# A change to a kernel

A Trainium2 kernel in Tile. Each change is traced through the code before it is run; then its result is given, and at the end why.

## The inputs

From the reference program:

~~~python
kernel_name = 'mk_adj_preln_d2_adj_128_641b36'
def setup_inputs(seed: int = 0):
    np.random.seed(seed)
    _w = jnp.asarray
    def _rec_inputs():
        import jax
        import jax.numpy as jnp
        _gk = jax.random.key(seed)
        x = -0.003407 + 1.001 * jax.random.normal(jax.random.fold_in(_gk, 1), (3327, 128), jnp.float32)
        _a = jax.random.bernoulli(jax.random.fold_in(_gk, 2), 0.00961827, (3327, 3327))
        _a = jnp.logical_or(_a, jnp.swapaxes(_a, -1, -2))
        _a = jnp.logical_or(_a, jnp.eye(3327, dtype=bool))
        _af = _a.astype(jnp.float32)
        _af = _af * jax.random.uniform(jax.random.fold_in(_gk, 3), (3327, 3327), jnp.float32, 0.05, 1)
        adj = _af
        return x, adj
    x, adj = _rec_inputs()
    def _L0_gnn_setup():
        import jax, jax.numpy as jnp
        import numpy as np
        N = 1024
        IN_DIM = 128
        OUT_DIM = 128
        HEADS = 4
        def _gatv2_head(x, A_shape, w1, w2, a, Wlin):
            x1 = x @ w1
            x2 = x @ w2
            E = jax.nn.leaky_relu(x1[:, None, :] + x2[None, :, :], negative_slope=0.01)
            s = E @ a
            s = jnp.tanh(s / 8.0) * 8.0
            s = jnp.exp(s) * A_shape
            s = s / jnp.sum(s, axis=-1, keepdims=True)
            out = s @ x @ Wlin.T
            return jax.nn.leaky_relu(out, negative_slope=0.01)
        key = jax.random.key(seed)
        ks = jax.random.split(key, 7)
        x = jax.random.normal(ks[0], (N, IN_DIM), dtype=jnp.float32)
        A_shape = jax.random.uniform(ks[1], (N, N), dtype=jnp.float32)
        w1 = jax.random.normal(ks[2], (HEADS, IN_DIM, OUT_DIM), dtype=jnp.float32)
        w2 = jax.random.normal(ks[3], (HEADS, IN_DIM, OUT_DIM), dtype=jnp.float32)
        a = jax.random.normal(ks[4], (HEADS, OUT_DIM), dtype=jnp.float32)
        Wlin = jax.random.normal(ks[5], (HEADS, OUT_DIM, IN_DIM), dtype=jnp.float32) * (1.0 / np.sqrt(IN_DIM))
        w = jax.random.normal(ks[6], (OUT_DIM * HEADS, OUT_DIM), dtype=jnp.float32)
        return {'x': x, 'A_shape': A_shape, 'w1': w1, 'w2': w2, 'a': a, 'Wlin': Wlin, 'w': w}
    _L0_gnn_all = _L0_gnn_setup()
    _L0_gnn_in = {k: v for k, v in _L0_gnn_all.items() if k in ('w1', 'w2', 'a', 'Wlin', 'w', )}
    del _L0_gnn_all
    def _L1_gnn_setup():
        import jax, jax.numpy as jnp
        import numpy as np
        N = 8192
        IN_DIM = 128
        OUT_DIM = 128
        EDGE_P = 0.002
        key = jax.random.key(seed)
        k1, k2, k3, k4 = jax.random.split(key, 4)
        H = jax.random.normal(k1, (N, IN_DIM), dtype=jnp.float32)
        A = (jax.random.uniform(k2, (N, N)) < EDGE_P).astype(jnp.float32)
        limit = np.sqrt(6.0 / (IN_DIM + OUT_DIM)).astype(np.float32)
        W = jax.random.uniform(k3, (OUT_DIM, IN_DIM), minval=-limit, maxval=limit, dtype=jnp.float32)
        bound = 1.0 / np.sqrt(IN_DIM)
        b = jax.random.uniform(k4, (OUT_DIM,), minval=-bound, maxval=bound, dtype=jnp.float32)
        return {'H': H, 'A': A, 'W': W, 'b': b}
    _L1_gnn_all = _L1_gnn_setup()
    _L1_gnn_in = {k: v for k, v in _L1_gnn_all.items() if k in ('W', 'b', )}
    del _L1_gnn_all
    return {
        "x": x,
        "adj": adj,
        "L0_gnn_w1": _L0_gnn_in["w1"],
        "L0_gnn_w2": _L0_gnn_in["w2"],
        "L0_gnn_a": _L0_gnn_in["a"],
        "L0_gnn_Wlin": _L0_gnn_in["Wlin"],
        "L0_gnn_w": _L0_gnn_in["w"],
        "L1_gnn_W": _L1_gnn_in["W"],
        "L1_gnn_b": _L1_gnn_in["b"],
    }
~~~

## The kernel

This version passes the check below. Parts that the changes do not touch are left out, as marked.

~~~python
from contextlib import ExitStack
import concourse.bass as bass
import concourse.tile as tile
from concourse import mybir
from concourse.bass import ds
from concourse.masks import make_identity
from concourse._compat import with_exitstack
F32 = mybir.dt.float32
AF = mybir.ActivationFunctionType
OP = mybir.AluOpType
AX = mybir.AxisListType
PSUM = bass.MemoryType.PSUM
P = 128
SLOPE = 0.01
CAP = 8.0
EPS = 1e-5
BANK = 512
def _inv_sqrt(nc, pool, out, v):
    shape = list(v.shape)
    root = pool.tile(shape, F32, name="is_root")
    nc.scalar.activation(root, v, AF.Sqrt)
    r = pool.tile(shape, F32, name="is_r")
    nc.vector.reciprocal(r, root)
    q = pool.tile(shape, F32, name="is_q")
    nc.vector.tensor_mul(q, r, r)
    nc.vector.tensor_mul(q, q, v)
    nc.vector.tensor_scalar(q, q, -0.5, 1.5, op0=OP.mult, op1=OP.add)
    nc.vector.tensor_mul(out, r, q)
def _norm_relu(nc, pool, out, x):
    _, nb, d = x.shape
    big = [P, nb, d]
    tot = pool.tile([P, nb], F32, name="ln_tot")
    nc.vector.tensor_reduce(tot, x, AX.X, OP.add)
    mean = pool.tile([P, nb], F32, name="ln_mean")
    nc.vector.tensor_scalar(mean, tot, 1.0 / d, None, op0=OP.mult)
    nc.vector.tensor_sub(out, x, mean[:, :, None].to_broadcast(big))
    sq = pool.tile(big, F32, name="ln_sq")
    nc.scalar.activation(sq, out, AF.Square)
    sqs = pool.tile([P, nb], F32, name="ln_sqs")
    nc.vector.tensor_reduce(sqs, sq, AX.X, OP.add)
    var = pool.tile([P, nb], F32, name="ln_var")
    nc.vector.tensor_scalar(var, sqs, 1.0 / d, EPS, op0=OP.mult, op1=OP.add)
    rstd = pool.tile([P, nb], F32, name="ln_rstd")
    _inv_sqrt(nc, pool, rstd, var)
    nc.vector.scalar_tensor_tensor(out, out, 0.0, rstd[:, :, None].to_broadcast(big), op0=OP.max, op1=OP.mult)
from collections import deque
from functools import partial
SLOTS = 32
EXTRA = 40
HALF = 64
OVT = 3
ROW = 720
COLS = 709
WIDE = 712
FEAT = 64
PROJ = 197
WORK = 133
def _dense_layer0(tc, nc, x, adj, w1, w2, a, wlin, w, x_sb, ident):
    NP, D = x.shape
    H = w1.shape[0]
    NB = NP // P
    BIG = [P, NB, D]
    parts, at = [], 0
# ... lines 64 to 68 left out
    for lo in range(0, NB, 13):
        hi = min(NB, lo + 13)
        nc.sync.dma_start(x_sb[:, lo:hi, :], x_v[:, lo:hi, :])
    with ExitStack() as l0:
        res = l0.enter_context(tc.tile_pool(name="d_res", bufs=1))
        h_sb = res.tile(BIG, F32, name="d_h")
        hT = res.tile([P, NP], F32, name="d_hT")
        x2T = res.tile([P, H, NP], F32, name="d_x2T")
        w1_sb = res.tile([P, H, D], F32, name="d_w1")
        wlinT = res.tile([P, H, D], F32, name="d_wlinT")
        w_sb = res.tile([P, H, D], F32, name="d_w")
        aT = res.tile([P, H], F32, name="d_aT")
        lin = res.tile([P, H, P], F32, name="d_lin")
        sel = res.tile([P, H, 63], F32, name="d_sel")
        nc.scalar.dma_start(w1_sb, w1.rearrange("h k d -> k h d"))
        nc.scalar.dma_start(w_sb, w.rearrange("(h k) d -> k h d", k=P))
        with tc.tile_pool(name="d_pre", bufs=1) as pre, tc.tile_pool(
            name="d_pre_ps", bufs=4, space=PSUM
        ) as pre_ps:
            w2_sb = pre.tile([P, H, D], F32, name="d_w2")
            nc.scalar.dma_start(w2_sb, w2.rearrange("h k d -> k h d"))
            wlin_sb = pre.tile([P, H, D], F32, name="d_wlin")
            nc.scalar.dma_start(wlin_sb, wlin.rearrange("h o d -> o h d"))
            a_sb = pre.tile([H, D], F32, name="d_a")
            nc.scalar.dma_start(a_sb, a)
            pt = pre_ps.tile([P, H, P], F32, name="d_pre_t")
# ... lines 95 to 97 left out
            pt = pre_ps.tile([P, H, P], F32, name="d_pre_t")
# ... lines 99 to 104 left out
            for b0 in range(0, NB, 4):
                n = min(4, NB - b0)
                pt = pre_ps.tile([P, 4, P], F32, name="d_pre_t")
# ... lines 108 to 110 left out
                for h in range(H):
                    px = pre_ps.tile([P, BANK], F32, name="d_pre_x")
                    nc.tensor.matmul(px[:, :n * P], w2_sb[:, h, :], hT[:, b0 * P:(b0 + n) * P], start=True, stop=True)
                    nc.scalar.copy(x2T[:, h, b0 * P:(b0 + n) * P], px[:, :n * P])
        blk = l0.enter_context(tc.tile_pool(name="d_blk", bufs=1))
        rpool = l0.enter_context(tc.tile_pool(name="d_rpool", bufs=4))
        spool = l0.enter_context(tc.tile_pool(name="d_spool", bufs=2))
        tpool = l0.enter_context(tc.tile_pool(name="d_tpool", bufs=2))
        ps_sc = l0.enter_context(tc.tile_pool(name="d_ps_sc", bufs=2, space=PSUM))
        ps_tr = l0.enter_context(tc.tile_pool(name="d_ps_tr", bufs=1, space=PSUM))
        ps_acc = l0.enter_context(tc.tile_pool(name="d_ps_acc", bufs=1, space=PSUM))
        x_flat = x_sb.rearrange("p b d -> p (b d)")
        with tc.For_i(0, NB, 1) as ib:
            adjb = blk.tile([P, NP], F32, name="d_adjb")
            nc.sync.dma_start(adjb, adj[ds(ib * P, P), :])
            hTb = blk.tile([P, P], F32, name="d_hTb")
            nc.vector.tensor_copy(hTb, hT[:, ds(ib * P, P)])
            pu = ps_tr.tile([P, H, P], F32, name="d_tr")
            for h in range(H):
                nc.tensor.matmul(pu[:, h, :], w1_sb[:, h, :], hTb, start=True, stop=True)
            x1T = blk.tile([P, H, P], F32, name="d_x1T")
            nc.vector.tensor_copy(x1T, pu)
            pp = ps_acc.tile([P, P], F32, name="d_acc")
            for h in range(H):
                nc.tensor.matmul(pp[:, h:h + 1], x1T[:, h, :], aT[:, h:h + 1], start=True, stop=True)
            bias = blk.tile([P, H], F32, name="d_bias")
            nc.vector.tensor_scalar(bias, pp[:, :H], SLOPE / CAP, None, op0=OP.mult)
            outT = blk.tile([P, H, P], F32, name="d_outT")
            for h in range(H):
                s = spool.tile([P, NP], F32, name="d_s")
                for c0, width in parts:
                    chunks = [(o, min(BANK, width - o)) for o in range(0, width, BANK)]
                    ps = ps_sc.tile([P, 3, BANK], F32, name="d_ps")
                    for c, (o, n) in enumerate(chunks):
                        nc.tensor.matmul(ps[:, c, :n], lin[:, h, :], x2T[:, h, c0 + o:c0 + o + n], start=True, stop=False)
                    for m in range(32):
                        rs = []
                        for g in range(4):
                            r = rpool.tile([P, 3 * BANK - 256], F32, name="d_r")
# ... lines 150 to 169 left out
                tot = tpool.tile([P, 1], F32, name="d_tot")
                nc.vector.scalar_tensor_tensor(s, s, 1.0, adjb, op0=OP.mult, op1=OP.mult, accum_out=tot)
                inv = tpool.tile([P, 1], F32, name="d_inv")
                nc.vector.reciprocal(inv, tot)
                pa = ps_acc.tile([P, P], F32, name="d_acc")
                for j0 in range(0, NB, 4):
                    n = min(4, NB - j0)
                    pt = ps_tr.tile([P, 4, P], F32, name="d_tr")
                    for k in range(n):
                        nc.tensor.transpose(pt[:, k, :], s[:, (j0 + k) * P:(j0 + k + 1) * P], ident)
                    sT = tpool.tile([P, 4, P], F32, name="d_sT")
# ... lines 181 to 183 left out
                aggT = tpool.tile([P, P], F32, name="d_aggT")
                nc.vector.tensor_copy(aggT, pa)
                po = ps_tr.tile([P, 4, P], F32, name="d_tr")
                nc.tensor.matmul(po[:, 0, :], aggT, wlinT[:, h, :], start=True, stop=True)
                o1 = tpool.tile([P, P], F32, name="d_o1")
                nc.vector.tensor_scalar(o1, po[:, 0, :], inv, None, op0=OP.mult)
                o2 = tpool.tile([P, P], F32, name="d_o2")
                nc.vector.scalar_tensor_tensor(o2, o1, SLOPE, o1, op0=OP.mult, op1=OP.max)
                pq = ps_tr.tile([P, 4, P], F32, name="d_tr")
                nc.tensor.transpose(pq[:, 0, :], o2, ident)
                nc.vector.tensor_copy(outT[:, h, :], pq[:, 0, :])
            py = ps_acc.tile([P, P], F32, name="d_acc")
# ... lines 196 to 198 left out
def _sparse_layers(tc, nc, x, adj, w1, w2, a, wlin, w, gw, gb, gb_sb, gwT, x_sb, dinv, flag, ident, out):
    NP, D = x.shape
    H = w1.shape[0]
    NB = NP // P
    BIG = [P, NB, D]
    SEG = NP // 64
    NT = 32
    NG = 9
    WT = 8
    NW = NT // WT
    LATE = 1
    with ExitStack() as l0:
        res = l0.enter_context(tc.tile_pool(name="res", bufs=1))
        dram = l0.enter_context(tc.tile_pool(name="dram", bufs=1, space=bass.MemoryType.DRAM))
        tables = [dram.tile([NP + 1, ROW], F32, name=f"table{k}") for k in range(2)]
        hT_d = dram.tile([P, NP], F32, name="hT_d")
        xn_d = dram.tile([NP, D], F32, name="xn_d")
        part1_d = dram.tile([D, NP], F32, name="part1_d")
        part2_d = dram.tile([D, NP], F32, name="part2_d")
        NS = -(-NB // 4)
        AT_d = dram.tile([NS * NP, 4 * P], F32, name="AT_d")
        w1_sb = res.tile([P, H, D], F32, name="w1_sb")
        wlinT = res.tile([P, H, D], F32, name="wlinT")
        w_sb = res.tile([P, H, D], F32, name="w_sb")
        sel = res.tile([P, H, 63], F32, name="sel")
        p_all = res.tile([P, NB, 2 * H], F32, name="p_all")
        code = res.tile([P, NP], mybir.dt.uint16, name="code")
        epos = res.tile([P, 2 * OVT], F32, name="epos")
        tmask = res.tile([P, 16], F32, name="tmask")
        modsel = res.tile([P, P], F32, name="modsel")
        qmask = res.tile([P, 8], F32, name="qmask")
        hoff = res.tile([P, 2], F32, name="hoff")
        lower = res.tile([P, P], F32, name="lower")
        first = res.tile([P, 16], F32, name="first")
        rowid = res.tile([P, 1], F32, name="rowid")
        pa = l0.enter_context(tc.tile_pool(name="pa", bufs=1))
        pb = l0.enter_context(tc.tile_pool(name="pb", bufs=2))
        pat = l0.enter_context(tc.tile_pool(name="pat", bufs=4))
        ph = l0.enter_context(tc.tile_pool(name="ph", bufs=2))
        pr = l0.enter_context(tc.tile_pool(name="pr", bufs=2))
        pv = l0.enter_context(tc.tile_pool(name="pv", bufs=1))
        pe_ = l0.enter_context(tc.tile_pool(name="pe", bufs=1))
        ps_tr = l0.enter_context(tc.tile_pool(name="ps_tr", bufs=2, space=PSUM))
        ps_z = l0.enter_context(tc.tile_pool(name="ps_z", bufs=2, space=PSUM))
        ps_s = l0.enter_context(tc.tile_pool(name="ps_s", bufs=1, space=PSUM))
        ps_a = l0.enter_context(tc.tile_pool(name="ps_a", bufs=1, space=PSUM))
        ones = pv.tile([P, D], F32, name="xn")
        nc.vector.memset(ones, 1.0)
        nc.vector.memset(flag, 0.0)
        nc.gpsimd.iota(code, [[-1, NP]], base=NP, channel_multiplier=0, allow_small_or_imprecise_dtypes=True)
        nc.gpsimd.iota(epos, [[-P, 2 * OVT]], base=2 * NP, channel_multiplier=-1, allow_small_or_imprecise_dtypes=True)
        nc.gpsimd.iota(first, [[0, 2], [16, 4], [0, 2]], base=0, channel_multiplier=0, allow_small_or_imprecise_dtypes=True)
        nc.vector.tensor_scalar(first, first, float(NP * ROW), None, op0=OP.add)
        nc.gpsimd.iota(rowid, [[0, 1]], base=0, channel_multiplier=1, allow_small_or_imprecise_dtypes=True)
        nc.vector.tensor_scalar(hoff[:, :1], rowid, float(HALF), float(OVT * P), op0=OP.is_ge, op1=OP.mult)
        nc.vector.tensor_scalar(hoff[:, 1:], hoff[:, :1], float(OVT * P), None, op0=OP.add)
        nc.vector.tensor_scalar(rowid, hoff[:, :1], -HALF / (OVT * P), rowid, op0=OP.mult, op1=OP.add)
        for down in (hoff, rowid):
            nc.vector.tensor_scalar(down, down, -1.0, float(NP), op0=OP.mult, op1=OP.add)
        nc.gpsimd.affine_select(tmask, ones[:, :16], [[-8, 16]], OP.is_ge, 0.0, base=0, channel_multiplier=1)
        nc.gpsimd.affine_select(tmask, tmask, [[8, 16]], OP.is_ge, 0.0, base=7, channel_multiplier=-1)
# ... lines 260 to 265 left out
        def bank():
            return ps_tr.tile([P, 4, P], F32, name="tr").rearrange("p a b -> p (a b)")
        def inv_root(y, v):
            n = v.shape[1]
            yi, vi = y.bitcast(mybir.dt.int32), v.bitcast(mybir.dt.int32)
            nc.vector.tensor_scalar(yi, vi, 1, None, op0=OP.arith_shift_right)
            nc.vector.tensor_scalar(yi, yi, -1.0, float(0x5F3759DF), op0=OP.mult, op1=OP.add)
            yield
            q = pb.tile([P, n], F32, name="q")
            for _ in range(3):
                nc.vector.tensor_mul(q, y, y)
                nc.vector.scalar_tensor_tensor(q, q, -0.5, v, op0=OP.mult, op1=OP.mult)
                nc.vector.scalar_tensor_tensor(y, q, 1.5, y, op0=OP.add, op1=OP.mult)
                yield
        def finished(b):
            return max(0, 4 * (b // 4) - 2)
        def load(b):
            blks[b].adjb = pa.tile([P, NP], F32, name="adjb")
            nc.sync.dma_start(blks[b].adjb, adj[b * P:(b + 1) * P, :])
        def prep(b, k):
            adjb = blks[b].adjb
            csum = pb.tile([P, 4], F32, name="csum")
            deg = pb.tile([P, 1], F32, name="deg")
            yield
            def tables_step(j0):
                n = min(4, NB - j0)
                pt = ps_tr.tile([P, 4, P], F32, name="tr")
                for q in range(n):
                    nc.tensor.transpose(pt[:, q, :], adjb[:, (j0 + q) * P:(j0 + q + 1) * P], ident)
                at = pat.tile([P, 4, P], F32, name="at") if b else blks[0].at[j0 // 4 % 4]
                nc.scalar.copy(at[:, :n, :], pt[:, :n, :])
                at0 = (b // 4) * NP
                eng = nc.scalar if b else nc.sync
                eng.dma_start(AT_d[at0 + j0 * P:at0 + (j0 + n) * P, b % 4 * P:b % 4 * P + P].rearrange("(b p) c -> p b c", p=P),
                                  at[:, :n, :])
                js = range(min(n, finished(b) - j0))
                if len(js):
                    known.append(known_step(j0, js, at))
            def known_step(j0, js, at):
# ... lines 305 to 309 left out
                if j0 == 0:
                    k.part1 = pb.tile([P, P], F32, name="part1", bufs=1)
# ... lines 312 to 317 left out
            def known_on():
                known[:] = [f for f in known if next(f, "end") != "end"]
            SOME = 8 + 4 * 32
            cand = pb.tile([P, 2, SOME + 4 * 32], F32, name="cand", bufs=1)
# ... lines 322 to 329 left out
            for sgm in range(64):
                if sgm % 32 == 0:
                    codes = pa.tile([P, 2, part], mybir.dt.uint16, name="codes")
                    for i in range(2):
                        c0 = (sgm // 16 + i) * part
                        nc.vector.scalar_tensor_tensor(codes[:, i], adjb[:, c0:c0 + part], 0.0, code[:, c0:c0 + part],
                                                       op0=OP.not_equal, op1=OP.mult, accum_out=csum[:, sgm // 16 + i:sgm // 16 + i + 1])
                        yield
                c = sgm // 32
                nc.vector.max(cand[:, c, 8:].rearrange("p (r s) -> p r s", s=32)[:, :, sgm % 32],
                              codes.rearrange("p a b -> p (a b)")[:, sgm % 32 * SEG:(sgm % 32 + 1) * SEG])
                if sgm % 32 == 31:
                    nc.vector.max(cand[:, c, :8], cand[:, c, SOME:])
                if sgm % 4 == 3:
                    yield
# ... lines 345 to 355 left out
            if b:
                k.hTb = pb.tile([P, P], F32, name="hTb")
                nc.sync.dma_start(k.hTb, hT_d[:, b * P:(b + 1) * P])
            hTb = k.hTb
            nc.scalar.activation(adjb, adjb, AF.Copy, accum_out=deg)
            if 0 < b < NB - 1:
                load(b + 1)
            lists = pb.tile([P, 64 + 46], F32, name="lists")
            k.lists = lists
            for c in range(2):
                for r in range(SLOTS // 8):
                    top = lists[:, SLOTS * c + 8 * r:SLOTS * c + 8 * r + 8]
                    nc.vector.max(top, cand[:, c, :SOME])
                    yield
                    nc.vector.match_replace(out=cand[:, c, :SOME], in_to_replace=top, in_values=cand[:, c, :SOME], imm_value=0.0)
                    yield
            lq = pb.tile([P, 4, 8, 16], F32, name="lq", bufs=1)
            nc.vector.tensor_tensor(lq, modsel.rearrange("p (q s) -> p q s", q=8)[:, None].to_broadcast([P, 4, 8, 16]),
                                    lists[:, :64].rearrange("p (c s) -> p c s", c=4)[:, :, None, :].to_broadcast([P, 4, 8, 16]), OP.mult)
            yield
            yield
# ... lines 377 to 381 left out
            idx = pb.tile([P, NW, 16], mybir.dt.int32, name="idx")
            nc.vector.scalar_tensor_tensor(idx, pm[:, :64].rearrange("p (c t) -> p c t", c=4), -float(ROW),
                                           first[:, None, :].to_broadcast([P, NW, 16]), op0=OP.mult, op1=OP.add)
            k.idx = idx
            yield
            flat = cand[:, :, :SOME]
            for r in range(EXTRA // 8):
                top = lists[:, 64 + 8 * r:64 + 8 * r + 8]
                nc.vector.max(top, flat)
                yield
                if r < EXTRA // 8 - 1:
                    nc.vector.match_replace(out=flat, in_to_replace=top, in_values=flat, imm_value=0.0)
                yield
            dv = pb.tile([P, 3], F32, name="dv", bufs=4)
            nc.vector.tensor_scalar(dv[:, 1:2], deg, 1.0, 1e-30, op0=OP.add, op1=OP.max)
            nc.vector.tensor_scalar(dv[:, 2:], deg, 1.0, 0.0, op0=OP.add, op1=OP.is_gt)
            k.dv = dv
            yield
            ext = lists[:, 64:]
            some = pb.tile([P, EXTRA], F32, name="some")
            cnt = pb.tile([P, 1], F32, name="cnt")
# ... lines 403 to 411 left out
            end = pb.tile([P, 1], F32, name="end")
            nc.vector.tensor_sub(end, ext[:, 40:41], cnt)
            yield
            lsum = pb.tile([P, 1], F32, name="lsum")
            nc.vector.tensor_reduce(lsum, lists[:, :64 + EXTRA], AX.X, OP.add)
            miss = pb.tile([P, 1], F32, name="miss")
            nc.vector.tensor_reduce(miss, csum, AX.X, OP.add)
            nc.vector.tensor_tensor(miss, lsum, miss, OP.not_equal)
            nc.vector.tensor_add(flag, flag, miss)
            nc.vector.tensor_tensor(miss, end, hoff[:, 1:], OP.is_lt)
            nc.vector.tensor_add(flag, flag, miss)
            yield
            oi = pb.tile([P, 2 * OVT * P], F32, name="oi")
            nc.vector.tensor_scalar(oi, code[:, :2 * OVT * P], ext[:, 40:41], None, op0=OP.is_le)
            yield
            nc.vector.scalar_tensor_tensor(oi, code[:, :2 * OVT * P], end, oi, op0=OP.is_gt, op1=OP.mult)
            k.oi = oi
            yield
            yield
            yield
            pm = bank()
            ex_ps = pm[:, :2 * OVT * 46].rearrange("p (t c) -> p t c", c=46)
            for t in range(2 * OVT):
                nc.tensor.matmul(ex_ps[:, t, :], oi[:, t * P:(t + 1) * P], ext, start=True, stop=True)
            yield
            ex = pb.tile([P, 2 * OVT, 46], F32, name="ex")
            nc.scalar.copy(ex, ex_ps)
            yield
            rel = pb.tile([P, 2 * OVT], F32, name="rel")
            nc.vector.tensor_sub(rel, epos, ex[:, :, 40])
            big = [P, 2 * OVT, EXTRA]
            hit = pb.tile(big, F32, name="lq", bufs=1)
# ... lines 444 to 446 left out
            hits = pb.tile([P, 2 * OVT], F32, name="hits")
            nc.vector.tensor_reduce(hits, hit, AX.X, OP.add)
            idxo = pb.tile([P, 2, OVT], mybir.dt.int32, name="idxo")
# ... lines 450 to 455 left out
            x1b = pb.tile([P, H * D], F32, name="x1b")
# ... lines 457 to 461 left out
            x1n = pb.tile([P, H, P], F32, name="x1n")
            nc.scalar.activation(x1n, pm[:, :H * P].rearrange("p (h i) -> p h i", h=H), AF.Copy, scale=-1.0)
            pmx = pb.tile([P, 16, H], F32, name="pmx")
# ... lines 465 to 470 left out
            pex = pb.tile([P, 16, H], F32, name="pex")
# ... lines 472 to 474 left out
        def rows_in():
            state["turn"] += 1
            return pgs[state["turn"] % 4].tile([P, WT, WIDE], F32, name="g")
        def gather(b, hb, w):
            k = blks[b]
            tab = tables[hb].rearrange("r (c u) -> (r c) u", u=1)
            if w == NW:
                g, n, at = pe_.tile([P, OVT, WIDE], F32, name="ge"), OVT, k.idxo[:, hb]
            else:
                g, n, at = rows_in(), WT, k.idx[:, w, WT * hb:WT * hb + WT]
            def one(t):
                lo = 16 * (t // 2) if w < NW else 0
                return nc.gpsimd.indirect_dma_start(out=g[:, t, lo:COLS], out_offset=None, in_=tab,
                                                    in_offset=bass.IndirectOffsetOnAxis(ap=at[:, t:t + 1], axis=0))
            queue.extend((k, hb, w, partial(one, t)) for t in range(n))
            k.g[hb, w] = g
        def weights(b, hb):
            assert blks[b].turned
            c0 = b % 4 * P + HALF * hb
            nc.sync.dma_start(tables[hb][:NP, :HALF].rearrange("(p r) c -> p r c", p=P),
                              AT_d[b // 4 * NP:(b // 4 + 1) * NP, c0:c0 + HALF].rearrange("(p r) c -> p r c", p=P))
        def stage_z(k, hb, m, slot):
# ... lines 497 to 500 left out
            for hp in range(2):
                z = ps_z.tile([P, 2, BANK], F32, name="z")
                r = pr.tile([P, 2, BANK], F32, name=f"r{hp}")
# ... lines 504 to 522 left out
        def stage_r(k, hb, m, rs):
            n = 4 * P if m < 8 else OVT * P
            at = m % 2
            if at == 0:
                k.s = ps_s.tile([P, BANK], F32, name="s")
            for h in range(H):
                nc.tensor.matmul(k.s[32 * h:32 * h + 32, :n], sel[:, h, 31 - at:63 - at], rs[h // 2][:, h % 2, :n],
                                 start=(at == 0), stop=(at == 1 or m == 8))
        def finish(k, hb, w):
            g, s = k.g.pop((hb, w)), k.s
            nt, nk, nm = (WT, 4, 2) if w < NW else (OVT, OVT, 1)
            ssb = ph.tile([P, BANK], F32, name="ssb", bufs=1)
            nc.scalar.copy(ssb[:, :nk * P], s[:, :nk * P])
            if w < NW:
                wq = pb.tile([P, WT, 8], F32, name="wq")
# ... lines 538 to 541 left out
            pt = ps_tr.tile([P, 4, P], F32, name="tr")
# ... lines 543 to 545 left out
            sc = pb.tile([P, WT, H], F32, name="sc")
# ... lines 547 to 553 left out
            th = pb.tile([P, WT, H], F32, name="th")
            nc.scalar.activation(th[:, :nt], sc[:, :nt], AF.Tanh, scale=1.0 / CAP)
            pe = pb.tile([P, WT, H], F32, name="pe")
# ... lines 557 to 559 left out
            if w == 0:
                k.ag = ps_a.tile([P, 2, 256], F32, name="ag")
            ag = k.ag
            if w < NW:
                wt = pv.tile([P, WT, H, 8], F32, name="wt", bufs=2)
# ... lines 565 to 577 left out
            am = pb.tile([P, OVT, HALF], F32, name="am", bufs=1)
            wo = pv.tile([P, OVT, 8, H, 8], F32, name="wo")
# ... lines 580 to 595 left out
        def close(k, hb):
            ag, b = k.ag, k.b
            yield
            rec = pv.tile([P, 2], F32, name="rec")
# ... lines 600 to 602 left out
            agn = pv.tile([P, 2, D], F32, name="agn")
# ... lines 604 to 608 left out
            pt = ps_tr.tile([P, 4, P], F32, name="tr")
            for u in range(2):
                nc.tensor.transpose(pt[:, u, :], agn[:, u, :], ident)
            if hb == 0:
                k.agT = pv.tile([P, 16, H, 8], F32, name="agT")
# ... lines 614 to 618 left out
            po = ps_tr.tile([P, 4, P], F32, name="tr")
# ... lines 620 to 622 left out
            outT = pv.tile([P, H, P], F32, name="outT")
# ... lines 624 to 629 left out
            py = ps_tr.tile([P, 4, P], F32, name="tr")
# ... lines 631 to 633 left out
            xn = pv.tile([P, D], F32, name="xn")
            st = pb.tile([P, 1], F32, name="st")
# ... lines 636 to 639 left out
            two = pv.tile([P, 2, D], F32, name="agn")
# ... lines 641 to 645 left out
            pt = ps_tr.tile([P, 4, P], F32, name="tr")
# ... lines 647 to 650 left out
            rs = pb.tile([P, 2], F32, name="rs")
            yield from inv_root(rs, k.dv[:, :2])
            nc.vector.tensor_mul(dinv[:, b:b + 1], rs[:, 1:], k.dv[:, 2:])
            ph1 = ps_tr.tile([P, 4, P], F32, name="tr")
# ... lines 655 to 667 left out
        NCODE = 20
        NLIST = 42
        NPREP = 72
        SLOTP = 6 * 2 * NG
        AHEAD = 0.5
# ... lines 673 to 675 left out
        state = {"slot": 0, "fetched": 0, "g": 4, "ge": 1}
        state["early"], state["turn"] = None, -1
        ends, tails = [], []
        def advance(upto):
            for b in range(NB):
                while done[b] < NPREP and b * NPREP + done[b] < upto:
                    if next(preps[b], "end") == "end":
                        done[b] = NPREP
                    else:
                        done[b] += 1
                        assert done[b] < NPREP
# ... lines 687 to 700 left out
        def allow(kind):
            state[kind] += 1
        def issue():
            queue.popleft()[-1]()
        def trickle():
            while queue:
                issue()
        def arrived(k, hb, w):
            while any(q[0] is k and q[1:3] == (hb, w) for q in queue):
                issue()
        def slot():
            state["slot"] += 1
            t = state["slot"] / SLOTP
            for todo in (tails, ends):
                todo[:] = [f for f in todo if next(f, "end") != "end"]
            advance(NPREP * (1 + t + min(1.0, t) * AHEAD))
            fetch()
            trickle()
            if state["early"] is not None and next(state["early"], "end") == "end":
                state["early"] = None
        PIECE = 11
        PAIR = 2
        BEGUN = 12
        strips = {}
        early = {s: range(finished(4 * s), finished(4 * s) + BEGUN) for s in (1, 2, 3) if finished(4 * s) + BEGUN < NB - 3}
        def columns(v, part):
            at = 0
            while at < len(part):
                s, j = part[at]
                n = 1
                while n < 4 and at + n < len(part) and part[at + n] == (s, j + n):
                    n += 1
                w = min(4, NB - 4 * s) * P
                yield v[:, at:at + n, :w], AT_d[s * NP + j * P:s * NP + (j + n) * P, :w].rearrange("(j p) i -> p j i", p=P)
                at += n
        def strip(part):
            g = rows_in()
            v = g.rearrange("p t c -> p (t c)")[:, :PIECE * 4 * P].rearrange("p (j i) -> p j i", j=PIECE)
            for k, (to, of) in enumerate(columns(v, part)):
                eng = nc.scalar if k % 2 else nc.sync
                eng.dma_start(to, of)
            for at, key in enumerate(part):
                strips[key] = v[:, at]
        def begin():
# ... lines 745 to 748 left out
            thirds = pa.tile([P, NP], F32, name="adjb")[:, :3 * PAIR * BANK].rearrange("p (k j i) -> p k j i", k=3, j=PAIR)
            def bring(k):
                if k < len(pairs):
                    for to, of in columns(thirds[:, k % 3], pairs[k]):
                        nc.sync.dma_start(to, of)
# ... lines 754 to 758 left out
            for i, (s, j) in enumerate(work):
# ... lines 760 to 765 left out
                if j == early[s][-1]:
                    part2 = pv.tile([P, H, P], F32, name="outT").rearrange("p h i -> p (h i)")
# ... lines 768 to 771 left out
        def first_column(s):
            return early[s][-1] + 1 if s in early else finished(4 * s)
        def strip_in(s):
            n = min(4, NB - 4 * s)
            r0 = pr.tile([P, 2, BANK], F32, name="r0").rearrange("p k (b d) -> p k b d", b=4)[:, :, :n]
            r1 = pr.tile([P, 2, BANK], F32, name="r1").rearrange("p k (b d) -> p k b d", b=4)[:, :, :n]
            rows = slice(4 * s * P, (4 * s + n) * P)
            nc.sync.dma_start(r0[:, 0], xn_d[rows, :].rearrange("(b p) d -> p b d", p=P))
            if finished(4 * s):
                nc.sync.dma_start(r1[:, 0], part1_d[:, rows].rearrange("p (b i) -> p b i", b=n))
            if s in early:
                nc.sync.dma_start(r0[:, 1], part2_d[:, rows].rearrange("p (b i) -> p b i", b=n))
            return n, rows, r0, r1
        def strip_out(s, po, n, rows, r0, r1):
# ... lines 786 to 795 left out
            pt = ps_tr.tile([P, 4, P], F32, name="tr")
# ... lines 797 to 807 left out
        def layer1():
            ending, sums, ins = [], {}, {}
            for i, (s, j) in enumerate(work):
# ... lines 811 to 813 left out
                if s not in sums:
                    sums[s] = ps_z.tile([P, 2, BANK], F32, name="z")[:, 0]
# ... lines 816 to 830 left out
        with tc.tile_pool(name="pre", bufs=1) as pre, ExitStack() as images:
            lent = pe_.tile([P, OVT, WIDE], F32, name="ge").rearrange("p t c -> p (t c)")[:, :16 * P]
            blks[0].at = list(lent.rearrange("p (i k c) -> p i k c", i=4, k=4)[:, i] for i in range(4))
            lent = [pr.tile([P, 2, BANK], F32, name=name) for name in ("r0", "r1", "r0", "r1")]
# ... lines 835 to 838 left out
            cens = {lo: pre.tile([P, hi - lo, D], F32, name=f"cen{lo}") for lo, hi in spans if lo != 4}
            cens[4] = lent[0].rearrange("p k (b d) -> p (k b) d", d=D)
            turned = [lent[1][:, i] for i in range(2)]
            room = [images.enter_context(tc.tile_pool(name=f"image{i}", bufs=1)).tile(
# ... lines 843 to 849 left out
            rq3 = pre.tile([P, 8, 16], F32, name="rq3")
            nc.gpsimd.affine_select(rq3, ones[:, :1].to_broadcast([P, 8, 16]), [[-1, 8], [-8, 16]], OP.is_equal, 0.0,
                                    base=0, channel_multiplier=1)
            rq = pre.tile([P, 8], F32, name="rq")
            nc.vector.tensor_reduce(rq, rq3, AX.X, OP.add)
            nc.vector.tensor_copy(modsel.rearrange("p (q s) -> p q s", q=8), rq[:, :, None].to_broadcast([P, 8, 16]))
            mean = pre.tile([P, NB, 2], F32, name="mean")
            wa = pre.tile([P, 3 * H], F32, name="wa")
            zero = pre.tile([1, ROW // 3], F32, name="zero")
# ... lines 859 to 861 left out
            def norm(b0, n):
                st6 = pre.tile([P, n, 6], F32, name=f"st{b0}")
# ... lines 864 to 866 left out
                var = pre.tile([P, n], F32, name=f"var{b0}")
                nc.vector.tensor_scalar(var, mean[:, b0:b0 + n, 1], EPS, None, op0=OP.add)
                neg = pre.tile([P, n], F32, name=f"neg{b0}")
                nc.vector.tensor_scalar(neg, mean[:, b0:b0 + n, 0], -1.0, None, op0=OP.mult)
                rstd = pre.tile([P, n], F32, name=f"rstd{b0}")
# ... lines 872 to 880 left out
            def weights_of_scores():
                nc.vector.tensor_mul(prod, w2_sb, a_bc)
                nc.vector.tensor_reduce(wa[:, :H], prod, AX.X, OP.add)
                nc.vector.tensor_mul(prod, w1_sb, a_bc)
                nc.vector.tensor_reduce(wa[:, H:2 * H], prod, AX.X, OP.add)
                nc.vector.tensor_scalar(wa[:, 2 * H:], wa[:, H:2 * H], SLOPE, None, op0=OP.mult)
                nc.vector.tensor_scalar(wa[:, :H], wa[:, :H], SLOPE, None, op0=OP.mult)
            K = -(-NB // 4)
            imgs, hTs = {}, {}
            def features(i):
                b0, n = 4 * i, min(4, NB - 4 * i)
                img = room[i]
                nc.gpsimd.memset(img[:, :n, P + H:PROJ - FEAT], 1.0)
                nc.gpsimd.memset(img[:, :, COLS - FEAT:], 0.0)
                cen, rstd = normed.pop(b0)
                nc.vector.tensor_mul(img[:, :n, :P], cen, rstd[:, :, None].to_broadcast([P, n, D]))
                imgs[i] = img
            def turn(i):
                b0, n = 4 * i, min(4, NB - 4 * i)
                pt = ps_s.tile([P, BANK], F32, name="s")
                for k in range(n):
                    nc.tensor.transpose(pt[:, k * P:(k + 1) * P], imgs[i][:, k, :P], ident)
                hTs[i] = turned[i % 2]
                nc.scalar.copy(hTs[i][:, :n * P], pt[:, :n * P])
                nc.scalar.dma_start(hT_d[:, b0 * P:(b0 + n) * P], hTs[i][:, :n * P])
            def store(i, t):
                b0, n = 4 * i, min(4, NB - 4 * i)
                nc.sync.dma_start(tables[t][b0 * P:(b0 + n) * P, FEAT:].rearrange("(b p) c -> p b c", p=P), imgs[i][:, :n, :])
            def products(i):
# ... lines 910 to 912 left out
                for k0 in range(0, n, 2):
                    pz = ps_z.tile([P, 2, BANK], F32, name="z")
# ... lines 915 to 918 left out
                px = ps_a.tile([P, 2, 256], F32, name="ag")[:, 0, :12 * H].rearrange("p (k c) -> p k c", k=4)
# ... lines 920 to 928 left out
            a_sb = pre.tile([H, D], F32, name="a_sb")
            nc.sync.dma_start(a_sb, a)
            gw_sb = pre.tile([P, D], F32, name="gw_sb")
# ... lines 932 to 934 left out
            def turn_parameters():
                aT = pre.tile([P, H], F32, name="aT")
                pt = ps_z.tile([P, 2, BANK], F32, name="z")[:, 0].rearrange("p (h i) -> p h i", h=H)
# ... lines 938 to 940 left out
                pt = ps_z.tile([P, 2, BANK], F32, name="z")[:, 0].rearrange("p (h i) -> p h i", h=H)
# ... lines 942 to 947 left out
            with tc.manual_schedule():
                normed = {}
                def norms():
                    lo, hi = spans.pop(0)
                    cen, rstd = norm(lo, hi - lo)
                    for b0 in range(lo, hi, 4):
                        part = slice(b0 - lo, min(b0 + 4, hi) - lo)
                        normed[b0] = cen[:, part], rstd[:, part]
                def ahead(n):
                    while len(made) < min(n, K):
                        made.append(features(len(made)))
# ... lines 959 to 964 left out
                blks[0].hTb = pb.tile([P, P], F32, name="hTb")
# ... lines 966 to 990 left out
        pgs = [l0.enter_context(tc.tile_pool(name=f"pg{i}", bufs=1)) for i in range(4)]
# ... lines 992 to 1020 left out
def _dense_layer1(tc, nc, adj, gb_sb, gwT, x_sb, dinv, ident, out):
    NP = adj.shape[0]
    NB = NP // P
    D = gwT.shape[1]
    BIG = [P, NB, D]
    with ExitStack() as l1:
        res = l1.enter_context(tc.tile_pool(name="res1", bufs=1))
        apool = l1.enter_context(tc.tile_pool(name="apool", bufs=3))
        tpool = l1.enter_context(tc.tile_pool(name="tpool1", bufs=4))
        ps_t = l1.enter_context(tc.tile_pool(name="ps_t", bufs=4, space=PSUM))
        ps_o = l1.enter_context(tc.tile_pool(name="ps_o", bufs=2, space=PSUM))
        h1 = res.tile(BIG, F32, name="h1")
        _norm_relu(nc, res, h1, x_sb)
        hw = res.tile(BIG, F32, name="hw")
        for b0 in range(0, NB, 4):
            n = min(4, NB - b0)
            pt = ps_t.tile([P, 4, P], F32, name="pt")
            for k in range(n):
                nc.tensor.transpose(pt[:, k, :], h1[:, b0 + k, :], ident)
            h1T = tpool.tile([P, 4, P], F32, name="tT")
            nc.scalar.copy(h1T[:, :n, :], pt[:, :n, :])
            for k in range(n):
                po = ps_o.tile([P, D], F32, name="po")
# ... lines 1044 to 1046 left out
        for ib in range(NB):
            adjb = apool.tile([P, NP], F32, name="adj1")
            nc.sync.dma_start(adjb, adj[ib * P:(ib + 1) * P, :])
            po = ps_o.tile([P, D], F32, name="po")
            for j0 in range(0, NB, 4):
                n = min(4, NB - j0)
                pt = ps_t.tile([P, 4, P], F32, name="pt")
                for k in range(n):
                    nc.tensor.transpose(pt[:, k, :], adjb[:, (j0 + k) * P:(j0 + k + 1) * P], ident)
                aT1 = tpool.tile([P, 4, P], F32, name="tT")
# ... lines 1057 to 1062 left out
            t = tpool.tile([P, D], F32, name="t")
            nc.vector.tensor_add(t, po, hw[:, ib, :])
            t2 = tpool.tile([P, D], F32, name="t2")
            nc.scalar.activation(t2, t, AF.Relu, scale=dinv[:, ib:ib + 1])
            y = tpool.tile([P, D], F32, name="y")
# ... lines 1068 to 1083 left out
):
    nc = tc.nc
    NP, D = x.shape
    NB = NP // P
    BIG = [P, NB, D]
    const = ctx.enter_context(tc.tile_pool(name="const", bufs=1))
    ident = const.tile([P, P], F32, name="ident")
    make_identity(nc, ident)
    x_sb = const.tile(BIG, F32, name="x_sb")
    dinv = const.tile([P, NB], F32, name="dinv")
    flag = const.tile([P, 1], F32, name="flag")
    gwT = const.tile([P, D], F32, name="gwT")
    gb_sb = const.tile([P, D], F32, name="gb_sb")
    _sparse_layers(tc, nc, x, adj, w1, w2, a, wlin, w, gw, gb, gb_sb, gwT, x_sb, dinv, flag, ident, out)
    with tc.tile_pool(name="chk", bufs=1) as chk, tc.tile_pool(name="chk_ps", bufs=1, space=PSUM) as chk_ps:
        one = chk.tile([P, 1], F32, name="one")
        nc.vector.memset(one, 1.0)
        pf = chk_ps.tile([1, 1], F32, name="chk_f")
        nc.tensor.matmul(pf, flag, one, start=True, stop=True)
        missed = chk.tile([1, 1], mybir.dt.int32, name="missed")
# ... lines 1104 to 1108 left out
_N, _D = 3327, 128
_NPAD = 3328
def kernel(x, adj, L0_gnn_w1, L0_gnn_w2, L0_gnn_a, L0_gnn_Wlin, L0_gnn_w, L1_gnn_W, L1_gnn_b):
# ... lines 1112 to 1127 left out
    for name, v in given.items():
        v = _np.ascontiguousarray(v)
        arrays[f"in_{name}_dram"] = v
        args.append(nc.dram_tensor(f"in_{name}_dram", v.shape, mybir.dt.from_np(v.dtype), kind="ExternalInput").ap())
    args.append(nc.dram_tensor("out_0_dram", (_NPAD, _D), F32, kind="ExternalOutput").ap())
# ... lines 1133 to 1137 left out
~~~

## The check

Each version is built for the chip and then run in the instruction-level simulator with its race detector on. The run must end, and the outputs must be finite and agree with the reference within bounds. A version can fail by a data race, a semaphore race, a deadlock, NaN or inf, wrong values, a read of memory that it has not written, or a refusal by the build. The simulator fills memory that was never written with NaN and refuses most reads of bytes that still belong to an earlier tile. Tile gives a tile its slot at its first write; tiles of one tag take their slots in the order in which the code first writes them, while other ready work may be reordered; a deadlock over slots is found when the kernel is built.

## Change 1, to the kernel above

~~~diff
--- before.py
+++ after.py
@@ -49,6 +49,7 @@
 EXTRA = 40
 HALF = 64
 OVT = 3
+FOUND = 2
 ROW = 720
 COLS = 709
 WIDE = 712
@@ -231,9 +232,10 @@
         lower = res.tile([P, P], F32, name="lower")
         first = res.tile([P, 16], F32, name="first")
         rowid = res.tile([P, 1], F32, name="rowid")
+        own = res.tile([P, 2, P], F32, name="own")
         pa = l0.enter_context(tc.tile_pool(name="pa", bufs=1))
         pb = l0.enter_context(tc.tile_pool(name="pb", bufs=2))
-        pat = l0.enter_context(tc.tile_pool(name="pat", bufs=4))
+        pat = l0.enter_context(tc.tile_pool(name="pat", bufs=3))
         ph = l0.enter_context(tc.tile_pool(name="ph", bufs=2))
         pr = l0.enter_context(tc.tile_pool(name="pr", bufs=2))
         pv = l0.enter_context(tc.tile_pool(name="pv", bufs=1))
@@ -251,7 +253,9 @@
         nc.vector.tensor_scalar(first, first, float(NP * ROW), None, op0=OP.add)
         nc.gpsimd.iota(rowid, [[0, 1]], base=0, channel_multiplier=1, allow_small_or_imprecise_dtypes=True)
         nc.vector.tensor_scalar(hoff[:, :1], rowid, float(HALF), float(OVT * P), op0=OP.is_ge, op1=OP.mult)
-        nc.vector.tensor_scalar(hoff[:, 1:], hoff[:, :1], float(OVT * P), None, op0=OP.add)
+        nc.vector.tensor_scalar(hoff[:, 1:], hoff[:, :1], float(FOUND * P), None, op0=OP.add)
+        nc.vector.memset(own, 0.0)
+        nc.vector.tensor_copy(own[:, :, :HALF], ident.rearrange("p (c e) -> p c e", c=2))
         nc.vector.tensor_scalar(rowid, hoff[:, :1], -HALF / (OVT * P), rowid, op0=OP.mult, op1=OP.add)
         for down in (hoff, rowid):
             nc.vector.tensor_scalar(down, down, -1.0, float(NP), op0=OP.mult, op1=OP.add)
@@ -284,7 +288,8 @@
             nc.sync.dma_start(blks[b].adjb, adj[b * P:(b + 1) * P, :])
         def prep(b, k):
             adjb = blks[b].adjb
-            csum = pb.tile([P, 4], F32, name="csum")
+            csum = pb.tile([P, 6], F32, name="csum")
+            sums = [4]
             deg = pb.tile([P, 1], F32, name="deg")
             yield
             def tables_step(j0):
@@ -334,6 +339,14 @@
                         c0 = (sgm // 16 + i) * part
                         nc.vector.scalar_tensor_tensor(codes[:, i], adjb[:, c0:c0 + part], 0.0, code[:, c0:c0 + part],
                                                        op0=OP.not_equal, op1=OP.mult, accum_out=csum[:, sgm // 16 + i:sgm // 16 + i + 1])
+                        lo, hi = max(c0, b * P), min(c0 + part, (b + 1) * P)
+                        if lo < hi:
+                            diag = pb.tile([P, P], F32, name="diag", bufs=1)[:, :hi - lo]
+                            mine = codes[:, i, lo - c0:hi - c0]
+                            nc.vector.scalar_tensor_tensor(diag, mine, -1.0, ident[:, lo - b * P:hi - b * P], op0=OP.mult, op1=OP.mult,
+                                                           accum_out=csum[:, sums[0]:sums[0] + 1])
+                            nc.vector.tensor_tensor(mine, mine, diag, OP.add)
+                            sums[0] += 1
                         yield
                 c = sgm // 32
                 nc.vector.max(cand[:, c, 8:].rearrange("p (r s) -> p r s", s=32)[:, :, sgm % 32],
@@ -362,13 +375,16 @@
                 load(b + 1)
             lists = pb.tile([P, 64 + 46], F32, name="lists")
             k.lists = lists
-            for c in range(2):
-                for r in range(SLOTS // 8):
-                    top = lists[:, SLOTS * c + 8 * r:SLOTS * c + 8 * r + 8]
-                    nc.vector.max(top, cand[:, c, :SOME])
-                    yield
-                    nc.vector.match_replace(out=cand[:, c, :SOME], in_to_replace=top, in_values=cand[:, c, :SOME], imm_value=0.0)
-                    yield
+            flat = cand[:, :, :SOME]
+            def select(r):
+                top = lists[:, 8 * r:8 * r + 8]
+                nc.vector.max(top, flat)
+                yield
+                if 8 * r + 8 < 2 * SLOTS + EXTRA:
+                    nc.vector.match_replace(out=flat, in_to_replace=top, in_values=flat, imm_value=0.0)
+                yield
+            for r in range(SLOTS // 4):
+                yield from select(r)
             lq = pb.tile([P, 4, 8, 16], F32, name="lq", bufs=1)
             nc.vector.tensor_tensor(lq, modsel.rearrange("p (q s) -> p q s", q=8)[:, None].to_broadcast([P, 4, 8, 16]),
                                     lists[:, :64].rearrange("p (c s) -> p c s", c=4)[:, :, None, :].to_broadcast([P, 4, 8, 16]), OP.mult)
@@ -384,14 +400,8 @@
                                            first[:, None, :].to_broadcast([P, NW, 16]), op0=OP.mult, op1=OP.add)
             k.idx = idx
             yield
-            flat = cand[:, :, :SOME]
-            for r in range(EXTRA // 8):
-                top = lists[:, 64 + 8 * r:64 + 8 * r + 8]
-                nc.vector.max(top, flat)
-                yield
-                if r < EXTRA // 8 - 1:
-                    nc.vector.match_replace(out=flat, in_to_replace=top, in_values=flat, imm_value=0.0)
-                yield
+            for r in range(SLOTS // 4, SLOTS // 4 + EXTRA // 8):
+                yield from select(r)
             dv = pb.tile([P, 3], F32, name="dv", bufs=4)
             nc.vector.tensor_scalar(dv[:, 1:2], deg, 1.0, 1e-30, op0=OP.add, op1=OP.max)
             nc.vector.tensor_scalar(dv[:, 2:], deg, 1.0, 0.0, op0=OP.add, op1=OP.is_gt)
@@ -415,16 +425,18 @@
             lsum = pb.tile([P, 1], F32, name="lsum")
             nc.vector.tensor_reduce(lsum, lists[:, :64 + EXTRA], AX.X, OP.add)
             miss = pb.tile([P, 1], F32, name="miss")
-            nc.vector.tensor_reduce(miss, csum, AX.X, OP.add)
+            nc.vector.tensor_reduce(miss, csum[:, :sums[0]], AX.X, OP.add)
             nc.vector.tensor_tensor(miss, lsum, miss, OP.not_equal)
             nc.vector.tensor_add(flag, flag, miss)
             nc.vector.tensor_tensor(miss, end, hoff[:, 1:], OP.is_lt)
             nc.vector.tensor_add(flag, flag, miss)
             yield
             oi = pb.tile([P, 2 * OVT * P], F32, name="oi")
-            nc.vector.tensor_scalar(oi, code[:, :2 * OVT * P], ext[:, 40:41], None, op0=OP.is_le)
-            yield
-            nc.vector.scalar_tensor_tensor(oi, code[:, :2 * OVT * P], end, oi, op0=OP.is_gt, op1=OP.mult)
+            places = [t.rearrange("p (c e) -> p c e", c=2)[:, :, :FOUND * P] for t in (oi, code[:, :2 * OVT * P])]
+            nc.scalar.copy(oi.rearrange("p (c e) -> p c e", c=2)[:, :, FOUND * P:], own)
+            nc.vector.tensor_scalar(places[0], places[1], ext[:, 40:41], None, op0=OP.is_le)
+            yield
+            nc.vector.scalar_tensor_tensor(places[0], places[1], end, places[0], op0=OP.is_gt, op1=OP.mult)
             k.oi = oi
             yield
             yield
@@ -479,7 +491,11 @@
             k = blks[b]
             tab = tables[hb].rearrange("r (c u) -> (r c) u", u=1)
             if w == NW:
-                g, n, at = pe_.tile([P, OVT, WIDE], F32, name="ge"), OVT, k.idxo[:, hb]
+                g, n, at = pe_.tile([P, OVT, WIDE], F32, name="ge"), FOUND, k.idxo[:, hb]
+                if b + hb == 0:
+                    nc.vector.memset(g[HALF:, FOUND:], 0.0)
+                rows = b * P + HALF * hb
+                nc.sync.dma_start(g[:HALF, FOUND, :COLS], tables[hb][rows:rows + HALF, :COLS])
             else:
                 g, n, at = rows_in(), WT, k.idx[:, w, WT * hb:WT * hb + WT]
             def one(t):
~~~

### Trace

1. Hunks in order.
- `FOUND = 2`, beside `OVT = 3`, `HALF = 64`.
- New `own` [128, 2, 128] fp32 in `res`, 1 KiB per partition. `pat` goes from 4 to 3 bufs, freeing one [128, 4, 128] slot of 2 KiB.
- `hoff[:, 1:]` uses `FOUND * P`; `own` is zeroed and `ident` is copied into it.
- `csum` grows to 6 columns; counter `sums`.
- The diagonal code is removed from `codes` through a new tag `diag` (512 B).
- The per-half selection becomes one selection over `flat`; the extra rounds reuse `select`.
- The `miss` reduce reads `csum[:, :sums[0]]`.
- `oi` is written through `places` on VectorE and from `own` on ScalarE.
- `gather`, case `w == NW`: 2 indirect gathers instead of 3, a memset only when `b + hb == 0`, and a direct DMA into `g[:HALF, FOUND, :COLS]` (tag `ge`, pool `pe`, bufs 1).

2. Space and `pat`. Net SBUF change is +1024 +512 -2048 bytes, so it shrinks. For `b > 0` each `at` is written by the scalar copy and read by the `AT_d` DMA and, where `js` is not empty, by a `known_step`. Can three slots all be held by pending steps? The body of `known_step` and the calls of `known_on` are left out, so the printed lines decide nothing here. A slot deadlock stays an open possibility, without printed support.

3. `own`. `own[:, :, :HALF]` is [128, 2, 64]; `ident.rearrange("p (c e) -> p c e", c=2)` is [128, 2, 64]. The shapes agree. The memset covers columns 64 to 127 of each half, and `make_identity` precedes the call of `_sparse_layers`. All 256 columns are written before the first read.

4. Diagonal removal. `codes` is [P, 2, part] and 32 segments of `SEG = 3328 // 64 = 52` fill it, so 2·part = 1664 and part = 832. The values of `c0` are 0, 832, 1664, 2496. Block 0: columns 0 to 127 lie in part 0, one piece, `csum[:, 4]`, `sums[0]` = 5. Block 6: 768 to 895 straddles 832, two pieces of 64 columns, `csum[:, 4]` and `csum[:, 5]`, `sums[0]` = 6. Block 13 starts at 1664, one piece. Block 19: 2432 to 2559 straddles 2496, two pieces. Block 25: 3200 to 3327, one piece. No block has more than two pieces, so 6 columns suffice, and the reduce over `csum[:, :sums[0]]` touches only written columns. `mine + diag` is either the code or 0, exact in fp32 below 3329 and representable in uint16. Both inputs start at partition 0. The sum of `csum` becomes the sum of off-diagonal codes, which is what `lsum` counts.

5. Selection. `SLOTS // 4` = 8 rounds write `lists[:, 0:64]`; rounds 8 to 12 write `lists[:, 64:104]`. The condition `8 * r + 8 < 104` skips the replace only at r = 12, as before. `flat` is the two-dimensional view that the old extra rounds already gave to `max` and `match_replace`, with 2 × 136 candidates. A row has about 3327 × 0.0191 ≈ 64 off-diagonal neighbours, well inside 104 places. The consumers of slot order (`stage_z`, `finish`) are left out.

6. `hoff` and `oi`. After the final flip, `hoff[:, 1]` is 3328 - 256 = 3072 for rows below 64 and 3328 - 384 - 256 = 2688 for the rest, so each half has 256 overflow places. With a mean of 64 and a deviation near 8, a row overflows 64 slots by about 3 entries, about 200 per half of 64 rows. Some halves may exceed 256; that raises `flag`, whose consumer is left out and appears to select the dense functions. `oi` is 768 columns, viewed [128, 2, 384]. `places[0]` covers columns 0 to 255 of each half and the scalar copy covers 256 to 383, matching `own` [128, 2, 128]. Every column is written before the matmuls on `oi[:, t * P:(t + 1) * P]`. The columns are disjoint and Tile tracks the tile's accesses. No gap remains.

7. The `ge` tile in `gather`. The line `g, n, at = pe_.tile([P, OVT, WIDE], F32, name="ge"), FOUND, k.idxo[:, hb]` makes a new tile [128, 3, 712] on each call, 26 blocks × 2 halves = 52 times, all in one slot. Writers on each call:
- `one(t)` for t = 0, 1, with `lo = 0`: `g[:, 0, 0:709]` and `g[:, 1, 0:709]`, 128 partitions.
- the direct DMA: `g[:64, 2, 0:709]`.
- `nc.vector.memset(g[HALF:, FOUND:], 0.0)`: partitions 64 to 127 of plane 2, only when b = 0 and hb = 0.

Call (0, 0): plane 2 is complete. Call (0, 1): `b + hb` = 1, no memset, so partitions 64 to 127 of plane 2 have no writer under this tile. Call (13, 0) and the last call (25, 1) are the same. Those bytes hold the zeros written for the tile of (0, 0).

8. Are those bytes read? The reading instructions in `stage_z` and `finish` are left out, and the diff alters neither function. The printed lines fix their extent. `finish` pops `g` and sets `nt, nk, nm = ... (OVT, OVT, 1)`, so three planes are processed. `stage_r` takes `n = OVT * P` = 384 columns for m = 8, that is 128 entries for each of three planes. `wo` is [P, OVT, 8, H, 8] and `am` is [P, OVT, HALF], both 128 partitions by 3 planes. Before the change plane 2 was gathered on all 128 partitions, and unchanged code with these extents consumes it whole. The added memset of exactly that region is of use only because the region is read. In call (0, 1) the read therefore lands on bytes last written under the earlier `ge` tile, and the check states that the simulator refuses such a read.

9. Remaining points in `gather`. The memset starts at partition 64 in SBUF, a single-operand VectorE write. The DMA source for b = 25, hb = 1 is rows 3264 to 3327 of a table of 3329 rows, columns 0 to 708 of 720, in bounds. Columns 0 to 63 come from `weights` and columns 64 on from `store`; both are DRAM pool tiles that Tile tracks, and the order of calls in `fetch` is left out. The first `ge` gather tile follows the lent `blks[0].at` tile in the single slot, as before, with its first write now issued at the `gather` call instead of from `queue`.

10. Weighing. Steps 3 to 6 close. The `pat` reduction could deadlock at build, which would come first, but no printed line shows it. The fault of steps 7 and 8 holds on every schedule: the overflow window of block 0, second half, should read `g[64:128, 2]` without having written it. The forecast is a refused read of another tile's data.

Verdict before the run: it reads memory that it has not written, or goes out of bounds (chance of passing: 6 in 100).

### Result

The version read memory that it had not written, or went out of bounds.

~~~text
RuntimeError: Attempt to read data for sbuf tensor ge_1704 (id: 196) accessed memory that's potentially conflicting with
  - ge_802 (line 494, id: 97)
~~~

## Trying a fix

Steps 7 and 8 found this fault: ge_1704 is a later overflow tile, read over bytes that still belong to ge_802, made by the `pe_.tile` call in `gather` (line 494). A repair must write `g[HALF:, FOUND:]` under every `ge` tile that `gather` makes.

~~~diff
--- before.py
+++ after.py
@@ -493,6 +493,5 @@
             if w == NW:
                 g, n, at = pe_.tile([P, OVT, WIDE], F32, name="ge"), FOUND, k.idxo[:, hb]
-                if b + hb == 0:
-                    nc.vector.memset(g[HALF:, FOUND:], 0.0)
+                nc.vector.memset(g[HALF:, FOUND:], 0.0)
                 rows = b * P + HALF * hb
                 nc.sync.dma_start(g[:HALF, FOUND, :COLS], tables[hb][rows:rows + HALF, :COLS])
~~~

With the memset on all 52 calls, the two gathers, the direct DMA and the memset cover columns 0 to 708 of all three planes under each tile. No space is added. The memset may wait on VectorE for the slot, but the direct DMA already needed that slot at the same call. Hidden so far are later values: the order of `weights` before `gather`, and halves with over 256 overflow entries. Passing is likely. Chance of passing: 83 in 100.

The patched version passed the check.

The pass confirms that the `ge` tile lacked a writer; the patched version was not run on a chip. Each tile now gets its own zeros, but by the printed lines the slot already held them, so the patch only quiets the check and the values read stay the same. It gives up the single fill, as the memset is issued 52 times instead of once. That the refused bytes lie in `g[HALF:, FOUND:]` was inferred, as the reads are left out; the condition on the memset is all that differs, so the pass bears the inference out. The "must" of the try is too strict: one `ge` tile allocated once and filled once would also give those bytes a writer.

## Why change 1 failed

The deciding rule is the check's: most reads of bytes that still belong to an earlier tile are refused, even when those bytes hold the wanted zeros. Before the change `n` was `OVT`, so every overflow tile gathered plane 2 on all 128 partitions. On a chip (not run) likely only the checker objects: the printed lines show no later writer of those bytes in the single slot.

The trace in hindsight. Step 7 decided it by listing the writers per call. One remark is false: step 6 says that the consumer of `flag` is left out, but `nc.tensor.matmul(pf, flag, one, start=True, stop=True)` is printed; what is done with `pf` and `missed` is left out. Step 8 inferred the read from the `OVT` extents, since lines of `stage_z` and `finish` are left out; the message bears out a stale read of a `ge` tile without naming the region. The `pat` doubt of step 2 is settled: the build found no deadlock, and the patched version keeps `bufs=3`. The overflow counts in step 6 were an estimate, and the role of `flag` there was a guess; the patched version has those lines unchanged, so they do no harm in the simulator on these inputs. Whether `flag` was raised is not shown.

To carry over. When a fill is made once but the tile is allocated anew on every trip, list the writers of each region for the second trip. A constant region whose read is among the most reads that the check refuses over an earlier tile's bytes has to be filled again under each new tile, or belong to one tile that is allocated once and reused.
